# A change to a kernel

A Trainium2 kernel in raw Bass. Each change is traced through the code before it is run; then its result is given, and at the end why.

## The inputs

From the reference program:

~~~python
kernel_name = 'mk_adj_preln_d1_adj_r2_1bf779'
_drawn_inputs = setup_inputs
def setup_inputs(seed: int=0):
    np.random.seed(seed)
    _w = jnp.asarray
    def _rec_inputs():
        import jax
        import jax.numpy as jnp
        _gk = jax.random.key(seed)
        x = 0.0002141 + 1 * jax.random.normal(jax.random.fold_in(_gk, 1), (128, 64, 384), jnp.float32)
        _a = jax.random.bernoulli(jax.random.fold_in(_gk, 2), 0.125, (128, 64, 64))
        _a = jnp.logical_or(_a, jnp.swapaxes(_a, -1, -2))
        _a = jnp.logical_or(_a, jnp.eye(64, dtype=bool))
        adj = _a.astype(jnp.int32)
        return (x, adj)
    x, adj = _rec_inputs()
    def _L0_gnn_setup():
        import jax, jax.numpy as jnp
        import numpy as np
        B, S, HID, DEP, DS, NTYPES = (8, 128, 384, 64, 384, 45)
        NEG = -1000000000.0
        key = jax.random.key(seed)
        ks = jax.random.split(key, 10)
        sc = lambda fan_in: 1.0 / np.sqrt(fan_in)
        return {'h': jax.random.normal(ks[0], (B, S, HID), dtype=jnp.float32), 'dep_type_matrix': jax.random.randint(ks[1], (B, S, S), 0, NTYPES), 'dep_emb_table': jax.random.normal(ks[2], (NTYPES, DEP), dtype=jnp.float32), 'W1_w': jax.random.normal(ks[3], (HID + DEP, DS), dtype=jnp.float32) * sc(HID + DEP), 'W1_b': jnp.zeros((DS,), dtype=jnp.float32), 'W2_w': jax.random.normal(ks[4], (HID + DEP, DS), dtype=jnp.float32) * sc(HID + DEP), 'W2_b': jnp.zeros((DS,), dtype=jnp.float32), 'gcn_w': jax.random.normal(ks[5], (HID, HID), dtype=jnp.float32) * sc(HID), 'gcn_b': jnp.zeros((HID,), dtype=jnp.float32), 'Wo_w': jax.random.normal(ks[6], (DS, HID), dtype=jnp.float32) * sc(DS), 'Wo_b': jnp.zeros((HID,), dtype=jnp.float32)}
    _L0_gnn_all = _L0_gnn_setup()
    _L0_gnn_in = {k: v for k, v in _L0_gnn_all.items() if k in ('dep_emb_table', 'W1_w', 'W1_b', 'W2_w', 'W2_b', 'gcn_w', 'gcn_b', 'Wo_w', 'Wo_b')}
    del _L0_gnn_all
    return {'x': x, 'adj': adj, 'L0_gnn_dep_emb_table': _L0_gnn_in['dep_emb_table'], 'L0_gnn_W1_w': _L0_gnn_in['W1_w'], 'L0_gnn_W1_b': _L0_gnn_in['W1_b'], 'L0_gnn_W2_w': _L0_gnn_in['W2_w'], 'L0_gnn_W2_b': _L0_gnn_in['W2_b'], 'L0_gnn_gcn_w': _L0_gnn_in['gcn_w'], 'L0_gnn_gcn_b': _L0_gnn_in['gcn_b'], 'L0_gnn_Wo_w': _L0_gnn_in['Wo_w'], 'L0_gnn_Wo_b': _L0_gnn_in['Wo_b']}
def setup_inputs(seed=0):
    import zlib
    import numpy as np
    out = dict(_drawn_inputs(seed))
    spreads = {'L0_gnn_W1_b': (0.0, 0.1),
     'L0_gnn_W2_b': (0.0, 0.1),
     'L0_gnn_gcn_b': (0.0, 0.1),
     'L0_gnn_Wo_b': (0.0, 0.1)}
    factors = {}
    for name, (base, spread) in spreads.items():
        noise = np.random.default_rng([zlib.crc32(name.encode()), seed]).standard_normal(out[name].shape)
        drawn = base * np.exp(spread * noise) if base else spread * noise
        out[name] = jnp.asarray(drawn.astype(out[name].dtype))
    for name, factor in factors.items():
        out[name] = (out[name] * factor).astype(out[name].dtype)
    return out
~~~

## The kernel

This version passes the check below. Parts that the changes do not touch are left out, as marked.

~~~python
import concourse.bass as bass
from concourse import mybir
from contextlib import ExitStack
def gnn_layer_program(nc, x, adj, emb, W1, b1, W2, b2, gcn_w, gcn_b, Wo, bo, out):
    f32, f16, i32 = mybir.dt.float32, mybir.dt.float16, mybir.dt.int32
    ALU, ACT, AX = mybir.AluOpType, mybir.ActivationFunctionType, mybir.AxisListType
    ABSMAX, MAX = bass.bass_isa.ReduceOp.absmax, bass.bass_isa.ReduceOp.max
    P = 128
    GRAPHS, S, D = x.shape
    NT, DE = emb.shape
    DC = D // P
    KT = 4
    GT = P // S
    N = KT * P
    HALF = GRAPHS // GT // 2
    NSUP = GRAPHS * S // N
    EDGE = 1
    EPS = 1e-5
    HIDDEN = 2.0 ** 100
    H_SCALE = 2.0 ** 10
    W_TOP = 2.0 ** 13
    PROJ = 2.0 ** -18
    A_SCALE = 2.0 ** 14
    Z_DOWN = 2.0 ** -14
    Y_SCALE = H_SCALE * PROJ
    S_SCALE = Y_SCALE * H_SCALE
    TINY = 2.0 ** -40
    EXP_MASK = 0x7F800000
    EXP_FLIP = 254 << 23
    COEF_STEPS = 20
    TYPED = range(EDGE + 1, NT)
# ... lines 32 to 35 left out
    with ctx:
        def sb(name, shape, dt=f32):
            return ctx.enter_context(nc.sbuf_tensor(name, shape, dt))
        def sem(name):
            return ctx.enter_context(nc.semaphore(name))
# ... lines 41 to 50 left out
        bo_all = sb("bo_all", [P, 1, D])
# ... lines 52 to 58 left out
        QUARTERS = 4
# ... lines 60 to 66 left out
        scale = sb("scale", [P, 3])
        warm = sb("warm", [P, 1])
        exp_scale = sb("exp_scale", [P, 1])
        exp_nscale = sb("exp_nscale", [P, 1])
# ... lines 71 to 81 left out
        x_all = sb("x_all", [P, NSUP, KT, D])
        adj_all = sb("adj_all", [P, NSUP * KT, S], i32)[:, :, :]
        bias_all = adj_all.bitcast(f32)
        w1_raw, w2_raw, w1T, w2T = (x_all[:, NSUP - 4 + n, 0:DC, :] for n in range(4))
        m_raw = x_all[:, NSUP - 5, 0:DC, :]
        stats6 = sb("stats6", [P, KT, 6])
        var_d = sb("var_d", [P, KT])[:, :]
# ... lines 89 to 108 left out
        scores = sb("scores", [P, KT, S])
        row_max = sb("row_max", [P, KT])
        exp_bias = sb("exp_bias", [P, KT])
        row_sum = sb("row_sum", [P, KT])
        row_inv = sb("row_inv", [P, KT])
# ... lines 114 to 120 left out
        excess = z32[:, :, :].rearrange("p c n -> p (c n)")[:, 0:2 * HALF // QUARTERS * S]\
                 .rearrange("p (t j) -> p t j", j=S)
        ty_x, ty_h, ty_hT_flat, ty_misc = (x_all[:, NSUP - 8 + n, :, :].rearrange("p k d -> p (k d)")
                                           for n in range(4))
        ty_x = ty_x.rearrange("p (k d) -> p k d", k=KT)
# ... lines 126 to 144 left out
        bank = [ctx.enter_context(nc.psum_tensor(f"bank{i}", [P, 512], f32)) for i in range(8)]
        G_BANK, Z_BANK, HG_BANK, T_BANK, O_BANK = (1, 2, 0), (3, 4, 5), (1, 2, 0, 3), (4, 5, 0), (1, 2, 3, 4)
        LAST_Z_BANK = (5, 0, 6)
        score_bank = bank[6][:, :].rearrange("p (k g j) -> p k g j", k=KT, g=GT)
        attT_bank = bank[7][:, :].bitcast(f16)[:, 0:N].rearrange("p (k g i) -> p k g i", k=KT, g=GT)
        names = """score_copied summed masked hg_moved attT_copied last_z_split attT_cleared ident16_made weighted
# ... lines 151 to 154 left out
            m_scale_ready m_high m_split gw_high gw_split gw_vector wo_high wo_split first_rows_done
            top_types top_types_all types_known consts_made bias_made stats_ready coef_ready h_ready t_done
            t_high t_split g_done g_copied g_high g_split hg_done hg_high hg_split dot_done s_done scored
            maxed exp_bias_ready exp_done inverted att_ready attT_done attT_high z_done z_copied z_high
            z_split o_done o_added x_biased stored ty_emb_loaded ty_pe_setup ty_dve_setup ty_free ty_loaded
            ty_stats_ready ty_coef_ready ty_h_ready ty_t_done ty_hT_ready ty_rows_done ty_rows_ready
            ty_staged ty_column_done ty_dve_step ty_equal_done ty_term_done ty_added ty_base_made row_ready""".split()
        sems = {n: sem(n) for n in names}
        (score_copied, summed, masked, hg_moved, attT_copied, last_z_split, attT_cleared, ident16_made, weighted,
# ... lines 164 to 167 left out
         m_scale_ready, m_high, m_split, gw_high, gw_split, gw_vector, wo_high, wo_split, first_rows_done,
         top_types, top_types_all, types_known, consts_made, bias_made, stats_ready, coef_ready, h_ready, t_done,
         t_high, t_split, g_done, g_copied, g_high, g_split, hg_done, hg_high, hg_split, dot_done, s_done,
         scored, maxed, exp_bias_ready, exp_done, inverted, att_ready, attT_done, attT_high, z_done, z_copied,
         z_high, z_split, o_done, o_added, x_biased, stored, ty_emb_loaded, ty_pe_setup, ty_dve_setup, ty_free,
         ty_loaded, ty_stats_ready, ty_coef_ready, ty_h_ready, ty_t_done, ty_hT_ready, ty_rows_done,
         ty_rows_ready, ty_staged, ty_column_done, ty_dve_step, ty_equal_done, ty_term_done, ty_added,
         ty_base_made, row_ready) = [sems[n] for n in names]
        block = ctx.enter_context(nc.Block())
        LAST = NSUP - 1
        SC_M, SC_WO, SC_GCN = 0, 1, 2
        MOVES = 16 * 2 * GT
        def typed(eng):
            eng.wait_ge(types_known, 1)
            return eng.If(eng.value_load(has_types[0:1, 0:1], min_val=0, max_val=1))
        @block.sync
        def _(sp):
            def load_x(s):
                sp.dma_start(x_all[:, s, :, :], x_rows[s, :, :, :]).then_inc(x_loaded, 16)
            def store_out(s):
                sp.wait_ge(o_added, KT * (s + 1))
                sp.dma_start(out_rows[s, :, :, :], x_all[:, s, :, :]).then_inc(stored, 16)
            def move_hg(s):
                sp.wait_ge(hg_split, KT * (s + 1))
                if not isinstance(s, int) or s >= 1:
                    sp.wait_ge(z_done, DC * s)
                for g in range(GT):
                    rows = slice(g * S, (g + 1) * S)
                    sp.dma_start(hg_parts[0:S, :, g, :], hg_lo[rows, :, :]).then_inc(hg_moved, 16)
                    sp.dma_start(hg_parts[S:2 * S, :, g, :], hg_hi[rows, :, :]).then_inc(hg_moved, 16)
# ... lines 198 to 226 left out
            for k in range(KT):
                sp.wait_ge(o_added, KT * LAST + k + 1)
                sp.dma_start(out_rows[LAST, :, k, :], x_all[:, LAST, k, :]).then_inc(stored, 16)
            sp.wait_ge(stored, 16 * (LAST + KT))
        @block.gpsimd
        def _(pool):
            nc.gpsimd.memset(e_col[:, :], 1.0).then_inc(e_one, 1)
            nc.gpsimd.memset(ident[:, :], 0.0).then_inc(ident_zeroed, 1)
            nc.gpsimd.memset(ones[:, :], 1.0).then_inc(ones_made, 1)
            pool.wait_ge(ident_zeroed, 1)
            nc.gpsimd.affine_select(out=ident[:, :], in_=ident[:, :], compare_op=ALU.not_equal, fill=1.0,
                                    base=0, pattern=[[-1, P]], channel_multiplier=1).then_inc(ident_made, 1)
            nc.gpsimd.memset(attT_hi[:, :, :, :], 0.0).then_inc(attT_cleared, 1)
            def coefficients(s, stats, mul, add, counted):
                mean_e, mean_o, m2_e, m2_o = (stats[:, :, n] for n in (1, 4, 2, 5))
                done = 0
                def step(dst, in0, in1, op):
                    nonlocal done
                    if done:
                        pool.wait_ge(counted, COEF_STEPS * s + done)
                    nc.gpsimd.tensor_tensor(dst, in0, in1, op).then_inc(counted, 1)
                    done += 1
                step(root_sq, mean_e, mean_o, ALU.subtract)
                step(root_sq, root_sq, root_sq, ALU.mult)
                step(root_sq, root_sq, const["spread"], ALU.mult)
                step(var_d, m2_e, m2_o, ALU.add)
                step(var_d, var_d, root_sq, ALU.add)
                step(var_d, var_d, const["d_eps"], ALU.add)
                step(root, var_d, const["minus_half"], ALU.pow)
                step(var_d, var_d, const["minus_half"], ALU.mult)
                for _ in range(2):
                    step(root_sq, root, root, ALU.mult)
                    step(root_sq, root_sq, var_d, ALU.mult)
                    step(root_sq, root_sq, const["three_halves"], ALU.add)
                    step(root, root, root_sq, ALU.mult)
                step(mul, root, const["h_scale"], ALU.mult)
                step(root_sq, mean_e, mean_o, ALU.add)
                step(root_sq, root_sq, mul, ALU.mult)
                step(add, root_sq, const["minus_half"], ALU.mult)
                assert done == COEF_STEPS
            def main_coefficients(s):
                pool.wait_ge(stats_ready, s + 1)
                if not isinstance(s, int) or s >= 1:
                    pool.wait_ge(h_ready, KT * s)
                coefficients(s, stats6, ln_mul, ln_add, coef_ready)
            pool.dma_start(bo_all[:, 0, :], bo.partition_broadcast(P)).then_inc(bo_loaded, 16)
            def g_low_parts(s):
                for c in range(DC):
                    pool.wait_ge(g_high, DC * s + c + 1)
                    nc.gpsimd.tensor_tensor(g_parts[:, c, :, 1, :], g_graphs[:, c, :, :], g_parts[:, c, :, 0, :],
                                            ALU.subtract).then_inc(g_split, 1)
            for n, value in enumerate(const_values.values()):
                nc.gpsimd.memset(const_all[:, n, :], value)
            ins = nc.gpsimd.memset(minus_edge[:, :], -float(EDGE))
            ins.then_inc(consts_made, 1)
            pool.wait_ge(consts_made, 1)
            pool.wait_ge(ident_made, 1)
            nc.gpsimd.tensor_copy(ident16[:, :], ident[:, :]).then_inc(ident16_made, 1)
            main_coefficients(0)
            pool.wait_ge(weight_peaks, 1)
            nc.gpsimd.partition_all_reduce(peak_all[:, DC + 2:DC + 3], peak_part[:, DC + 2:DC + 3], P,
                                           ABSMAX).then_inc(weight_peaks_all, 1)
            pool.wait_ge(m_peaks, DC + 1)
            nc.gpsimd.partition_all_reduce(peak_all[:, 0:DC + 1], peak_part[:, 0:DC + 1], P,
                                           ABSMAX).then_inc(m_peaks_all, 1)
            main_coefficients(1)
            pool.wait_ge(top_types, QUARTERS)
            nc.gpsimd.partition_all_reduce(top_all[:, :], top_type[:, :], P, MAX).then_inc(top_types_all, 1)
            nc.gpsimd.tensor_scalar(bias_all[:, :, :], adj_all[:, :, :], -float(EDGE), HIDDEN,
                                    ALU.add, ALU.mult).then_inc(bias_made, 1)
            with typed(pool):
                with pool.Fori(0, NSUP) as s:
                    pool.wait_ge(ty_stats_ready, s + 1)
                    coefficients(s, ty_stats6, ty_ln_mul, ty_ln_add, ty_coef_ready)
                pool.wait_ge(ty_free, NSUP + 1)
            pool.wait_ge(wo_peak, 1)
            nc.gpsimd.partition_all_reduce(peak_all[:, DC + 1:DC + 2], peak_part[:, DC + 1:DC + 2], P,
                                           ABSMAX).then_inc(wo_peak_all, 1)
            pool.wait_ge(bo_loaded, 16)
            def iteration(s, prev=True, cur=True, nxt2=True):
                if cur and prev:
                    g_low_parts(s)
                if prev:
                    for c in (range(DC) if cur else (1,)):
                        pool.wait_ge(z_high, DC * (s - 1) + c + 1)
                        nc.gpsimd.tensor_tensor(z_lo[:, c, :], z32[:, c, :], z_hi[:, c, :],
                                                ALU.subtract).then_inc(z_split, 1)
                if nxt2:
                    main_coefficients(s + 2)
                if cur:
                    pool.wait_ge(h_ready, KT * (s + 1))
                    nc.gpsimd.tensor_tensor(x_all[:, s, :, :], x_all[:, s, :, :],
                                            bo_all[:, :, :].broadcast_to([P, KT, D]),
                                            ALU.add).then_inc(x_biased, 1)
            iteration(0, prev=False)
            iteration(1)
            with pool.Fori(2, LAST - 1) as s:
                iteration(s)
            iteration(LAST - 1, nxt2=False)
            iteration(LAST, nxt2=False)
            iteration(LAST + 1, cur=False, nxt2=False)
        @block.scalar
        def _(act):
            act.dma_start(w2_raw, W2[0:D, :].rearrange("(c p) e -> p c e", p=P)).then_inc(w2_loaded, 16)
            act.wait_ge(e_one, 1)
            act.dma_start(e_col[0:DE, :], emb[EDGE, :].rearrange("(k o) -> k o", o=1)).then_inc(e_loaded, 16)
            act.dma_start(w1_dep[0:DE, :], W1[D:D + DE, :]).then_inc(dep_loaded, 16)
            act.dma_start(w1_dep[DE:DE + 1, :], b1.rearrange("(o e) -> o e", o=1)).then_inc(dep_loaded, 16)
            act.dma_start(w2_dep[0:DE, :], W2[D:D + DE, :]).then_inc(dep_loaded, 16)
            act.dma_start(w2_dep[DE:DE + 1, :], b2.rearrange("(o e) -> o e", o=1)).then_inc(dep_loaded, 16)
            act.wait_ge(ones_made, 1)
            nc.scalar.activation(warm[:, :], ones[:, 0:1], ACT.Exp)
            def normalise(s):
                act.wait_ge(coef_ready, COEF_STEPS * (s + 1))
                if not isinstance(s, int) or s >= 1:
                    act.wait_ge(t_done, DC * s)
                for k in range(KT):
                    nc.scalar.activation(h_tok[:, k, :], x_all[:, s, k, :], ACT.Relu, bias=ln_add[:, k:k + 1],
                                         scale=ln_mul[:, k:k + 1]).then_inc(h_ready, 1)
            def transposed_high(s):
                if not isinstance(s, int) or s >= 1:
                    act.wait_ge(s_done, s)
                for c in range(DC):
                    act.wait_ge(t_done, DC * s + c + 1)
                    nc.scalar.activation(hT_hi[:, c, :], bank[T_BANK[c]][:, :], ACT.Copy).then_inc(t_high, 1)
            def g_chunk_out(s, c):
                act.wait_ge(g_done, DC * s + c + 1)
                nc.scalar.activation(g32[:, c, :], bank[G_BANK[c]][:, :], ACT.Identity,
                                     bias=pair_bias[:, c:c + 1], scale=PROJ).then_inc(g_copied, 1)
            def hg_high_part(s, k):
                act.wait_ge(hg_done, KT * s + k + 1)
                nc.scalar.activation(hg_hi[:, k, :], bank[HG_BANK[k]][:, 0:D], ACT.Copy,
                                     scale=PROJ).then_inc(hg_high, 1)
            def types_excess(n):
                if n == 0:
                    act.wait_ge(consts_made, 1)
                    act.wait_ge(adj_loaded, 16)
                if n == QUARTERS // 2:
                    act.wait_ge(adj_rest_loaded, 16)
                size = 2 * HALF // QUARTERS
                if n:
                    act.wait_ge(top_types, n)
                nc.scalar.activation(excess, adj_all[:, n * size:(n + 1) * size, :], ACT.Relu,
                                     bias=minus_edge[:, 0:1], accum_out=top_type[:, n:n + 1]).then_inc(top_types, 1)
            for c in range(DC):
                act.wait_ge(w_transposed, c + 1)
                nc.scalar.activation(w1T[:, c, :], bank[c][:, 0:D], ACT.Copy).then_inc(w_copied, 1)
            for c in range(DC):
                if c == DC - 1:
                    normalise(0)
                act.wait_ge(m_done, c + 1)
                nc.scalar.activation(m_raw[:, c, :], bank[c][:, 0:D], ACT.Copy).then_inc(m_copied, 1)
            act.wait_ge(weight_scales_ready, 1)
            for c in range(DC):
                nc.scalar.activation(gw_hi[:, c, 0:D], gcn_raw[:, c, 0:D], ACT.Copy,
                                     scale=scale[:, SC_GCN:SC_GCN + 1]).then_inc(gw_high, 1)
            transposed_high(0)
            types_excess(0)
# ... lines 385 to 387 left out
            for c in range(DC):
                nc.scalar.activation(m_hi[:, c, :], m_raw[:, c, :], ACT.Copy,
                                     scale=scale[:, SC_M:SC_M + 1]).then_inc(m_high, 1)
            nc.scalar.activation(gw_hi[:, :, D], pair_vec[:, 1, :], ACT.Copy,
                                 scale=scale[:, SC_M:SC_M + 1]).then_inc(gw_high, 1)
            for k in range(1, KT):
                hg_high_part(0, k)
# ... lines 395 to 400 left out
            with typed(act):
                with act.Fori(0, NSUP) as s:
                    act.wait_ge(ty_coef_ready, COEF_STEPS * (s + 1))
                    for k in range(KT):
                        ins = nc.scalar.activation(ty_h[:, k, :], ty_x[:, k, :], ACT.Relu,
                                                   bias=ty_ln_add[:, k:k + 1], scale=ty_ln_mul[:, k:k + 1])
                    ins.then_inc(ty_h_ready, 1)
                act.wait_ge(ty_free, NSUP + 1)
            def iteration(s, prev=True, prev2=True, cur=True, nxt=True, nxt2=True):
                z_bank = Z_BANK if cur else LAST_Z_BANK
                for c in range(DC):
                    if cur and prev:
                        act.wait_ge(g_split, DC * (s - 1) + c + 1)
                        g_chunk_out(s, c)
                    if c == (0 if prev2 else DC - 1) and prev:
                        act.wait_ge(attT_done, s)
                        if prev2:
                            act.wait_ge(z_done, DC * (s - 1))
                        nc.scalar.activation(attT_parts[:, :, :, :], attT_bank[:, :, :, :],
                                             ACT.Copy).then_inc(attT_copied, 1)
                if prev and not prev2:
                    act.wait_ge(wo_scale_ready, 1)
                    nc.scalar.activation(wo_hi[:, :, :], wo_raw[:, :, :], ACT.Copy,
                                         scale=scale[:, SC_WO:SC_WO + 1]).then_inc(wo_high, 1)
                if prev:
                    for c in range(DC):
                        act.wait_ge(z_done, DC * (s - 1) + c + 1)
                        if prev2:
                            act.wait_ge(z_split, DC * (s - 2) + c + 1)
                        nc.scalar.activation(z32[:, c, :], bank[z_bank[c]][:, :], ACT.Relu,
                                             bias=gcn_bias[:, c:c + 1], scale=Z_DOWN).then_inc(z_copied, 1)
                if cur and prev:
                    act.wait_ge(z_done, DC * s)
                    if prev2:
                        for k in range(KT):
                            hg_high_part(s, k)
                    else:
                        hg_high_part(s, 0)
                        hg_high_part(s, 1)
                        normalise(s + 1)
                        hg_high_part(s, 2)
                        hg_high_part(s, 3)
                if cur:
                    act.wait_ge(s_done, s + 1)
                    for part in range(2):
                        for g in range(GT):
                            nc.scalar.activation(score_parts[g * S:(g + 1) * S, part, :, :],
                                                 score_bank[part * S:(part + 1) * S, :, g, :],
                                                 ACT.Copy).then_inc(score_copied, 1)
                if nxt:
                    transposed_high(s + 1)
                if cur:
                    act.wait_ge(exp_bias_ready, s + 1)
                    for k in range(KT):
                        nc.scalar.activation(scores[:, k, :], scores[:, k, :], ACT.Exp,
                                             bias=exp_bias[:, k:k + 1], scale=exp_scale[:, 0:1],
                                             accum_out=row_sum[:, k:k + 1]).then_inc(exp_done, 1)
                if nxt2 and prev:
                    normalise(s + 2)
            iteration(0, prev=False, prev2=False)
            iteration(1, prev2=False)
            with act.Fori(2, LAST - 1) as s:
                iteration(s)
            iteration(LAST - 1, nxt2=False)
            iteration(LAST, nxt=False, nxt2=False)
            iteration(LAST + 1, cur=False, nxt=False, nxt2=False)
        @block.vector
        def _(dve):
            def statistics(s):
                dve.wait_ge(x_loaded, 16 * (s + 1))
                if not isinstance(s, int) or s >= 1:
                    dve.wait_ge(coef_ready, COEF_STEPS * s)
                for k in range(KT):
                    ins = nc.vector.bn_stats(stats6[:, k, :], x_all[:, s, k, :])
                ins.then_inc(stats_ready, 1)
            def transposed_low(s):
                for c in range(DC):
                    dve.wait_ge(t_high, DC * s + c + 1)
                    nc.vector.tensor_tensor(hT_lo[:, c, :], bank[T_BANK[c]][:, :], hT_hi[:, c, :],
                                            ALU.subtract).then_inc(t_split, 1)
            def magnitude(col, tensor, axis, counted):
                nc.vector.tensor_reduce(peak_part[:, col:col + 1], tensor, axis, ALU.max,
                                        apply_absolute_value=True).then_inc(counted, 1)
            def scales(lo, hi, base):
                dve.wait_ge(scale_step, base)
                nc.vector.tensor_scalar(peak_bits[:, lo:hi], peak[:, lo:hi].bitcast(i32), EXP_MASK, None,
                                        ALU.bitwise_and).then_inc(scale_step, 1)
                dve.wait_ge(scale_step, base + 1)
                nc.vector.tensor_scalar(flip_bits[:, lo:hi], peak_bits[:, lo:hi], -1.0, float(EXP_FLIP),
                                        ALU.mult, ALU.add).then_inc(scale_step, 1)
                nc.vector.tensor_scalar(unscale[:, lo:hi], peak_bits[:, lo:hi].bitcast(f32), 1.0 / W_TOP, None,
                                        ALU.mult).then_inc(scale_step, 1)
                dve.wait_ge(scale_step, base + 3)
                nc.vector.tensor_scalar(scale[:, lo:hi], flip_bits[:, lo:hi].bitcast(f32), W_TOP, None,
                                        ALU.mult).then_inc(scale_step, 1)
                dve.wait_ge(scale_step, base + 4)
            def low_part(low, raw, high, col):
                return nc.vector.scalar_tensor_tensor(low, raw, scale[:, col:col + 1], high,
                                                      ALU.mult, ALU.subtract)
            def hg_low_part(s, k):
                dve.wait_ge(hg_high, KT * s + k + 1)
                if not isinstance(s, int) or s >= 1:
                    dve.wait_ge(hg_moved, MOVES * s)
                nc.vector.scalar_tensor_tensor(hg_lo[:, k, :], bank[HG_BANK[k]][:, 0:D], PROJ,
                                               hg_hi[:, k, :], ALU.mult, ALU.subtract).then_inc(hg_split, 1)
# ... lines 506 to 509 left out
            dve.wait_ge(e_loaded, 16)
            nc.vector.tensor_copy(e_wide[:, :], e_col[:, :].broadcast_to([DE + 1, P])).then_inc(e_widened, 1)
            dve.wait_ge(gcn_loaded, 16)
            dve.wait_ge(gcn_b_loaded, 16)
            magnitude(DC + 2, gcn_raw[:, :, :], AX.XY, weight_peaks)
            def dot(out_col, rows, vector):
                if dots_made[0]:
                    dve.wait_ge(dot_done, dots_made[0])
                nc.vector.tensor_tensor_reduce(out=product[:, :], in0=rows, in1=vector, scale=1.0, scalar=0.0,
                                               op0=ALU.mult, op1=ALU.add, accum_out=out_col).then_inc(dot_done, 1)
                dots_made[0] += 1
            dots_made = [0]
# ... lines 522 to 527 left out
            dve.wait_ge(weight_peaks_all, 1)
            nc.vector.tensor_scalar(peak[:, SC_GCN:SC_GCN + 1], peak_all[:, DC + 2:DC + 3], TINY, None,
                                    ALU.max).then_inc(scale_step, 1)
            scales(SC_GCN, SC_GCN + 1, 1)
            nc.vector.tensor_scalar(gcn_bias[:, :], gcn_raw[:, :, D], scale[:, SC_GCN:SC_GCN + 1], Y_SCALE,
                                    ALU.mult, ALU.mult).then_inc(weight_scales_ready, 1)
            dve.wait_ge(q_copied, 1)
# ... lines 535 to 548 left out
            dve.wait_ge(scale_step, 6)
            nc.vector.tensor_scalar(peak[:, SC_M:SC_M + 1], peak[:, SC_M:SC_M + 1], TINY, None,
                                    ALU.max).then_inc(scale_step, 1)
            scales(SC_M, SC_M + 1, 7)
            nc.vector.tensor_scalar(pair_bias[:, :], pair_vec[:, 0, :], scale[:, SC_M:SC_M + 1], Y_SCALE,
                                    ALU.mult, ALU.mult).then_inc(m_scale_ready, 1)
            nc.vector.tensor_scalar(exp_scale[:, :], unscale[:, SC_M:SC_M + 1], 1.0 / S_SCALE, None, ALU.mult)
            nc.vector.tensor_scalar(exp_nscale[:, :], unscale[:, SC_M:SC_M + 1], -1.0 / S_SCALE, None, ALU.mult)
            statistics(1)
            hg_low_part(0, 0)
# ... lines 559 to 563 left out
            def g_high_part(s, c):
                dve.wait_ge(g_copied, DC * s + c + 1)
                nc.vector.tensor_copy(g_parts[:, c, :, 0, :], g_graphs[:, c, :, :]).then_inc(g_high, 1)
            def first_g(c):
                g_high_part(0, c)
                dve.wait_ge(g_high, c + 1)
                nc.vector.tensor_tensor(g_parts[:, c, :, 1, :], g_graphs[:, c, :, :], g_parts[:, c, :, 0, :],
                                        ALU.subtract).then_inc(g_split, 1)
# ... lines 572 to 575 left out
            dve.wait_ge(dot_done, 2 * DC + 1)
            nc.vector.tensor_scalar(pq_scaled[:, :], pq_all[:, :], scale[:, SC_M:SC_M + 1], S_SCALE,
                                    ALU.mult, ALU.mult).then_inc(scale_step, 1)
            first_g(0)
            dve.wait_ge(top_types_all, 1)
            nc.vector.tensor_reduce(top_one[:, :], top_all[:, :], AX.X, ALU.max).then_inc(top_types, 1)
            dve.wait_ge(top_types, QUARTERS + 1)
            nc.vector.tensor_scalar(has_types[:, :], top_one[:, :], 0.0, None,
                                    ALU.is_gt).then_inc(types_known, 1)
            first_g(1)
# ... lines 586 to 588 left out
            with typed(dve):
# ... lines 590 to 602 left out
                for n in range(2):
                    for c in range(DC):
                        at = (n * DC + c) * NT
                        nc.vector.tensor_scalar(ty_vec[:, n, c, :], bank[6][:, at:at + NT],
                                                pair_vec[:, n, c:c + 1], scale[:, SC_M:SC_M + 1],
                                                ALU.subtract, ALU.mult).then_inc(ty_dve_step, 1)
                nc.vector.tensor_scalar(ty_pq[:, :], bank[7][:, 0:NT], pq_all[:, 0:1], scale[:, SC_M:SC_M + 1],
                                        ALU.subtract, ALU.mult).then_inc(ty_dve_step, 1)
                for t in range(NT):
                    ins = nc.vector.memset(ty_value[:, t:t + 1], float(t))
                ins.then_inc(ty_dve_step, 1)
                dve.wait_ge(ty_dve_step, 2 * DC + 5)
                nc.vector.tensor_scalar(ty_vec[:, :, :, :], ty_vec[:, :, :, :], Y_SCALE, None,
                                        ALU.mult).then_inc(ty_dve_step, 1)
                nc.vector.tensor_scalar(ty_pq[:, :], ty_pq[:, :], S_SCALE, None, ALU.mult).then_inc(ty_dve_step, 1)
                dve.wait_ge(ty_dve_step, 2 * DC + 7)
                dve.wait_ge(bias_made, 1)
                nc.vector.sem_inc(ty_free, 1)
                with dve.Fori(0, NSUP) as s:
                    dve.wait_ge(ty_loaded, 32 * (s + 1))
                    here = bias_all[:, bass.ds(KT * s, KT), :]
                    nc.vector.tensor_scalar(here, ty_types, 1.0, -1.0, ALU.min, ALU.add).then_inc(ty_base_made, 1)
                    dve.wait_ge(ty_base_made, 2 * s + 1)
                    nc.vector.tensor_scalar(here, here, HIDDEN, None, ALU.mult).then_inc(ty_base_made, 1)
                    for k in range(KT):
                        ins = nc.vector.bn_stats(ty_stats6[:, k, :], ty_x[:, k, :])
# ... lines 629 to 634 left out
                    nc.vector.tensor_tensor(ty_row[:, :, :],
                                            bank[7][:, 0:KT * NT].rearrange("p (k t) -> p k t", k=KT),
                                            ty_pq[:, :].unsqueeze(1).broadcast_to([P, KT, NT]),
                                            ALU.add).then_inc(ty_rows_ready, 1)
                    with dve.Fori(TYPED.start, TYPED.stop) as t:
                        n = len(TYPED) * s + t - TYPED.start
                        nc.vector.tensor_copy(ty_stage, ty_vec[:, 0, :, bass.ds(t, 1)].broadcast_to([P, DC, P]))\
                          .then_inc(ty_staged, 1)
                        nc.vector.tensor_scalar(ty_equal, ty_types, ty_value[:, bass.ds(t, 1)], None,
                                                ALU.is_equal).then_inc(ty_equal_done, 1)
                        dve.wait_ge(ty_rows_ready, s + 1)
                        dve.wait_ge(ty_base_made, 2 * s + 2)
                        dve.wait_ge(ty_column_done, n + 1)
                        dve.wait_ge(ty_equal_done, n + 1)
                        for g in range(GT):
                            rows = slice(g * S, (g + 1) * S)
                            for k in range(KT):
                                at = k * P + g * S
                                nc.vector.scalar_tensor_tensor(
                                    ty_term[rows, k, :], bank[4][rows, at:at + S], ty_row[rows, k, bass.ds(t, 1)],
                                    ty_equal[rows, k, :], ALU.add, ALU.mult).then_inc(ty_term_done, 1)
                        dve.wait_ge(ty_term_done, GT * KT * (n + 1))
                        nc.vector.tensor_tensor(here, ty_term, here, ALU.add).then_inc(ty_added, 1)
                        dve.wait_ge(ty_added, n + 1)
                    nc.vector.sem_inc(ty_free, 1)
            def attention_high(s, prev2=True):
                dve.wait_ge(attT_copied, s)
                if prev2:
                    dve.wait_ge(z_done, DC * (s - 1))
                else:
                    dve.wait_ge(attT_cleared, 1)
                for g in range(GT):
                    nc.vector.tensor_copy(attT_hi[g * S:(g + 1) * S, :, g, :],
                                          attT_parts[0:S, :, g, :]).then_inc(attT_high, 1)
            def z_high_part(s, c):
                dve.wait_ge(z_copied, DC * s + c + 1)
                nc.vector.tensor_copy(z_hi[:, c, :], z32[:, c, :]).then_inc(z_high, 1)
            def add_output(s, tiles):
                dve.wait_ge(x_biased, s + 1)
                for k in tiles:
                    dve.wait_ge(o_done, KT * s + k + 1)
                    nc.vector.scalar_tensor_tensor(x_all[:, s, k, :], bank[O_BANK[k]][:, 0:D],
                                                   out_scale[:, 0:1], x_all[:, s, k, :],
                                                   ALU.mult, ALU.add).then_inc(o_added, 1)
            def iteration(s, prev=True, prev2=True, cur=True, nxt=True, nxt2=True):
                for c in range(DC):
                    if cur and prev:
                        if c == 0:
                            dve.wait_ge(s_done, s)
                        g_high_part(s, c)
                    if c == (0 if prev2 else DC - 1) and prev:
                        attention_high(s, prev2)
                if prev and not prev2:
                    dve.wait_ge(wo_high, 1)
                    low_part(wo_lo[:, :, :], wo_raw[:, :, :], wo_hi[:, :, :], SC_WO).then_inc(wo_split, 1)
                if prev:
                    for c in range(DC):
                        if prev2 and c == 0:
                            dve.wait_ge(o_done, KT * (s - 1))
                        z_high_part(s - 1, c)
                if nxt2 and (prev2 or not prev):
                    statistics(s + 2)
                if cur:
                    if prev:
                        for k in range(KT):
                            dve.wait_ge(hg_high, KT * s + k + 1)
                            nc.vector.tensor_scalar(row_term[:, k:k + 1], bank[HG_BANK[k]][:, D:D + 1], Y_SCALE,
                                                    pq_scaled[:, 0:1], ALU.mult, ALU.add).then_inc(row_ready, 1)
                            hg_low_part(s, k)
                    else:
                        dve.wait_ge(first_rows_done, 1)
                        dve.wait_ge(scale_step, 12)
                        nc.vector.tensor_scalar(row_term[:, :], bank[7][:, 0:KT], Y_SCALE, pq_scaled[:, 0:1],
                                                ALU.mult, ALU.add).then_inc(row_ready, KT)
                    if prev and not prev2:
                        statistics(s + 2)
                    if not prev:
                        transposed_low(1)
                    if not prev:
                        dve.wait_ge(bias_made, 1)
                    dve.wait_ge(row_ready, KT * (s + 1))
                    for k in range(KT):
                        nc.vector.tensor_scalar(masks[:, k, :], bias_all[:, KT * s + k, :], row_term[:, k:k + 1],
                                                None, ALU.add).then_inc(masked, 1)
                    dve.wait_ge(score_copied, 2 * GT * (s + 1))
                    nc.vector.tensor_tensor(scores[:, :, :], score_parts[:, 0, :, :], score_parts[:, 1, :, :],
                                            ALU.add).then_inc(summed, 1)
                    dve.wait_ge(summed, s + 1)
                    dve.wait_ge(masked, KT * (s + 1))
                    nc.vector.tensor_tensor(scores[:, :, :], scores[:, :, :], masks[:, :, :],
                                            ALU.add).then_inc(scored, 1)
                    dve.wait_ge(scored, s + 1)
                    nc.vector.tensor_reduce(row_max[:, :], scores[:, :, :], AX.X, ALU.max).then_inc(maxed, 1)
                    dve.wait_ge(maxed, s + 1)
                    nc.vector.tensor_scalar(exp_bias[:, :], row_max[:, :], exp_nscale[:, 0:1], None,
                                            ALU.mult).then_inc(exp_bias_ready, 1)
                if nxt and prev:
                    transposed_low(s + 1)
                early = 1 if nxt else 2
                if prev:
                    add_output(s - 1, range(early))
                if not prev:
                    dve.wait_ge(wo_peak_all, 1)
                    nc.vector.tensor_scalar(peak[:, SC_WO:SC_WO + 1], peak_all[:, DC + 1:DC + 2], TINY, None,
                                            ALU.max).then_inc(scale_step, 1)
                    scales(SC_WO, SC_WO + 1, 13)
                    nc.vector.tensor_scalar(out_half[:, :], unscale[:, SC_GCN:SC_GCN + 1], 1.0 / Y_SCALE, None,
                                            ALU.mult).then_inc(wo_scale_ready, 1)
                    dve.wait_ge(wo_scale_ready, 1)
                    nc.vector.tensor_scalar(out_scale[:, :], out_half[:, :], unscale[:, SC_WO:SC_WO + 1], None,
                                            ALU.mult).then_inc(scale_step, 1)
                if cur:
                    dve.wait_ge(exp_done, KT * (s + 1))
                    nc.vector.reciprocal(row_inv[:, :], row_sum[:, :]).then_inc(inverted, 1)
                    dve.wait_ge(inverted, s + 1)
                    nc.vector.tensor_tensor(att[:, :, :], scores[:, :, :],
                                            row_inv[:, :].unsqueeze(2).broadcast_to([P, KT, S]),
                                            ALU.mult).then_inc(weighted, 1)
                    dve.wait_ge(weighted, s + 1)
                    if prev:
                        dve.wait_ge(attT_done, s)
                    nc.vector.tensor_scalar(att_parts[:, :, 0, :], att[:, :, :], A_SCALE, None,
                                            ALU.mult).then_inc(att_high, 1)
                    dve.wait_ge(att_high, s + 1)
                    nc.vector.scalar_tensor_tensor(att_parts[:, :, 1, :], att[:, :, :], A_SCALE,
                                                   att_parts[:, :, 0, :], ALU.mult, ALU.subtract)\
                      .then_inc(att_ready, 1)
                if prev and nxt:
                    add_output(s - 1, range(early, KT))
            def last_aggregation():
                attention_high(LAST + 1)
                add_output(LAST - 1, range(2, KT))
                dve.wait_ge(o_done, KT * LAST)
                for c in (0, 1):
                    z_high_part(LAST, c)
                z_low_part(0)
                z_high_part(LAST, 2)
                z_low_part(2)
            def z_low_part(c):
                dve.wait_ge(z_high, DC * LAST + c + 1)
                nc.vector.tensor_tensor(z_lo[:, c, :], z32[:, c, :], z_hi[:, c, :],
                                        ALU.subtract).then_inc(last_z_split, 1)
# ... lines 777 to 785 left out
        def _(pe):
            def split_product(dst, left, right, before=None):
                last = None
                for c in range(DC):
                    if before:
                        before(c)
                    (lh, ll), (rh, rl) = left(c), right(c)
                    nc.tensor.matmul(dst, lh, rh, start=(c == 0), stop=False)
                    nc.tensor.matmul(dst, lh, rl, start=False, stop=False)
                    last = nc.tensor.matmul(dst, ll, rh, start=False, stop=(c == DC - 1))
                return last
            def hg_read(tiles):
                pe.wait_ge(hg_split, tiles)
# ... lines 799 to 818 left out
            def transposes(s, prev=True, after_g=False):
                pe.wait_ge(h_ready, KT * (s + 1))
                for c in range(DC):
                    if prev and c < 2:
# ... lines 823 to 831 left out
            def scores_of(s):
                for k in range(KT):
                    for g in range(GT):
                        cols = slice(k * P + g * S, k * P + (g + 1) * S)
                        for d in range(DC):
                            for n, part in enumerate((hT_hi, hT_lo)):
                                last = nc.tensor.matmul(score_bank[:, k, g, :], g_parts[:, d, GT * k + g, :, :],
                                                        part[:, d, cols], start=(d == 0 and n == 0),
                                                        stop=(d == DC - 1 and n == 1))
                last.then_inc(s_done, 1)
            def g_chunk(c, before=None):
                split_product(bank[G_BANK[c]][:, :],
                              lambda d: (m_hi[:, d, c * P:(c + 1) * P], m_lo[:, d, c * P:(c + 1) * P]),
                              lambda d: (hT_hi[:, d, :], hT_lo[:, d, :]), before).then_inc(g_done, 1)
            pe.wait_ge(m_copied, DC)
            transposes(0, prev=False)
            def chunk_ready(s):
                def wait(d):
                    if isinstance(s, int) and s == 0:
                        pe.wait_ge(gw_split, d + 1)
                    pe.wait_ge(t_split, DC * s + d + 1)
                return wait
            for k in range(KT):
                rows = slice(k * P, (k + 1) * P)
                split_product(bank[HG_BANK[k]][:, 0:D],
                              lambda d: (hT_hi[:, d, rows], hT_lo[:, d, rows]),
                              lambda d: (gw_hi[:, d, 0:D], gw_lo[:, d, 0:D]),
                              chunk_ready(0) if k == 0 else None).then_inc(hg_done, 1)
            for c in range(DC):
                hg_read(c + 1)
                g_chunk(c, (lambda d: pe.wait_ge(m_split, d + 1)) if c == 0 else None)
            with typed(pe):
                pe.wait_ge(ty_emb_loaded, 16)
# ... lines 865 to 913 left out
            transposes(1, prev=False, after_g=True)
            def iteration(s, prev2=True, cur=True, nxt=True):
                def transposed_attention():
                    pe.wait_ge(att_ready, s)
                    if prev2:
                        pe.wait_ge(attT_high, GT * (s - 1))
                        pe.wait_ge(attT_copied, s - 1)
                    else:
                        pe.wait_ge(ident16_made, 1)
                    for k in range(KT):
                        last = nc.tensor.transpose(attT_bank[:, k, :, :], att_parts[:, k, :, :], ident16[:, :])
                    last.then_inc(attT_done, 1)
                def hg_tile(k):
                    rows = slice(k * P, (k + 1) * P)
                    if k < DC:
                        pe.wait_ge(g_copied, DC * s + k + 1)
                    else:
                        pe.wait_ge(z_copied, DC * (s - 1) + 1)
                    split_product(bank[HG_BANK[k]][:, 0:D + 1],
                                  lambda d: (hT_hi[:, d, rows], hT_lo[:, d, rows]),
                                  lambda d: (gw_hi[:, d, :], gw_lo[:, d, :])).then_inc(hg_done, 1)
                early = 0 if prev2 else 2
                for c in range(DC):
                    if cur:
                        if c < 2 and prev2:
                            pe.wait_ge(o_added, KT * (s - 2) + c + 1)
                        g_chunk(c, chunk_ready(s) if c == 0 else None)
                    if c == 0 and prev2:
                        transposed_attention()
# ... lines 943 to 1010 left out
_INS = ['x', 'adj', 'L0_gnn_dep_emb_table', 'L0_gnn_W1_w', 'L0_gnn_W1_b', 'L0_gnn_W2_w', 'L0_gnn_W2_b',
        'L0_gnn_gcn_w', 'L0_gnn_gcn_b', 'L0_gnn_Wo_w', 'L0_gnn_Wo_b']
def kernel(**inputs):
# ... lines 1014 to 1019 left out
    for name in _INS:
        a = _np.ascontiguousarray(inputs[name])
        arrays[f"in_{name}_dram"] = a
        args.append(nc.dram_tensor(f"in_{name}_dram", a.shape, _mybir.dt.from_np(a.dtype), kind="ExternalInput").ap())
    shape = inputs['x'].shape
    args.append(nc.dram_tensor("out_0_dram", shape, _mybir.dt.float32, kind="ExternalOutput").ap())
# ... lines 1026 to 1029 left out
~~~

## The check

Each version is built for the chip and then run in the instruction-level simulator with its race detector on. The run must end, and the outputs must be finite and agree with the reference within bounds. A version can fail by a data race, a semaphore race, a deadlock, NaN or inf, wrong values, a read of memory that it has not written, or a refusal by the build. The simulator fills memory that was never written with NaN and refuses most reads of bytes that still belong to an earlier tile.

## Change 1, to the kernel above

~~~diff
--- before.py
+++ after.py
@@ -304,6 +304,11 @@
                                            ABSMAX).then_inc(wo_peak_all, 1)
             pool.wait_ge(bo_loaded, 16)
             def iteration(s, prev=True, cur=True, nxt2=True):
+                if cur:
+                    pool.wait_ge(h_ready, KT * (s + 1))
+                    for k in range(KT):
+                        nc.gpsimd.tensor_tensor(x_all[:, s, k, :], x_all[:, s, k, :], bo_all[:, 0, :],
+                                                ALU.add).then_inc(x_biased, 1)
                 if cur and prev:
                     g_low_parts(s)
                 if prev:
@@ -313,11 +318,6 @@
                                                 ALU.subtract).then_inc(z_split, 1)
                 if nxt2:
                     main_coefficients(s + 2)
-                if cur:
-                    pool.wait_ge(h_ready, KT * (s + 1))
-                    nc.gpsimd.tensor_tensor(x_all[:, s, :, :], x_all[:, s, :, :],
-                                            bo_all[:, :, :].broadcast_to([P, KT, D]),
-                                            ALU.add).then_inc(x_biased, 1)
             iteration(0, prev=False)
             iteration(1)
             with pool.Fori(2, LAST - 1) as s:
@@ -450,6 +450,9 @@
                 if nxt:
                     transposed_high(s + 1)
                 if cur:
+                    act.wait_ge(maxed, s + 1)
+                    nc.scalar.activation(exp_bias[:, :], row_max[:, :], ACT.Copy,
+                                         scale=exp_nscale[:, 0:1]).then_inc(exp_bias_ready, 1)
                     act.wait_ge(exp_bias_ready, s + 1)
                     for k in range(KT):
                         nc.scalar.activation(scores[:, k, :], scores[:, k, :], ACT.Exp,
@@ -670,8 +673,8 @@
                 dve.wait_ge(z_copied, DC * s + c + 1)
                 nc.vector.tensor_copy(z_hi[:, c, :], z32[:, c, :]).then_inc(z_high, 1)
             def add_output(s, tiles):
-                dve.wait_ge(x_biased, s + 1)
                 for k in tiles:
+                    dve.wait_ge(x_biased, KT * s + k + 1)
                     dve.wait_ge(o_done, KT * s + k + 1)
                     nc.vector.scalar_tensor_tensor(x_all[:, s, k, :], bank[O_BANK[k]][:, 0:D],
                                                    out_scale[:, 0:1], x_all[:, s, k, :],
@@ -725,9 +728,6 @@
                                             ALU.add).then_inc(scored, 1)
                     dve.wait_ge(scored, s + 1)
                     nc.vector.tensor_reduce(row_max[:, :], scores[:, :, :], AX.X, ALU.max).then_inc(maxed, 1)
-                    dve.wait_ge(maxed, s + 1)
-                    nc.vector.tensor_scalar(exp_bias[:, :], row_max[:, :], exp_nscale[:, 0:1], None,
-                                            ALU.mult).then_inc(exp_bias_ready, 1)
                 if nxt and prev:
                     transposed_low(s + 1)
                 early = 1 if nxt else 2
~~~

### Trace

1. The diff, hunk by hunk.
 - Pool `iteration`: the `bo_all` add into `x_all[:, s]` moves from the end to the front and becomes four adds, one per `k`. `x_biased` rises by KT=4 per `s` instead of 1.
 - ACT `iteration`: a wait on `maxed`, then a Copy from `row_max` to `exp_bias` scaled by `exp_nscale`, incrementing `exp_bias_ready`.
 - DVE `add_output`: one wait `x_biased >= s + 1` becomes a wait `KT * s + k + 1` per tile.
 - DVE `iteration`: the `maxed` wait and the `tensor_scalar` that wrote `exp_bias` are removed.

2. Sizes: GRAPHS=128, S=64, N=512, NSUP=16, LAST=15, GT=2, DC=3. No buffer is added or enlarged. `x_biased` ends at 64 instead of 16.

3. Can the early wait `pool.wait_ge(h_ready, KT * (s + 1))` block Pool before something ACT needs?
 - s=0 wants 4, from `normalise(0)`, which needs `coef_ready` 20. Pool issued `main_coefficients(0)` long before.
 - s=1 wants 8. Pool iteration 0 has already waited for this in `main_coefficients(2)`, through `h_ready, KT * s` with s=2.
 - A middle trip, s=7, wants 32, and `main_coefficients(8)` in trip 6 already waited for 32.
 - s=14 wants 60, already met inside trip 13 by `main_coefficients(15)`.
 - s=15 wants 64, from `normalise(15)` at the end of ACT iteration 13. Its coefficients came from Pool iteration 13. ACT iteration 13 needs `g_split` for s=12 and `z_split` for s=11, both made by Pool iterations up to 13.
 The moved wait therefore never needs work that Pool issues after it.

4. Who else touches `x_all[:, s]` before the earlier add?
 - DVE `bn_stats` reads it, then `stats_ready`, Pool coefficients, `coef_ready` and ACT `normalise(s)` follow. All four ACT reads increment `h_ready`, so 4*(s+1) covers both readers.
 - The x load is ordered ahead by `x_loaded, 16 * (s + 1)` in `statistics`.
 - The scratch views on slots 8 to 15 (`ty_x`, `m_raw`, `w1_raw` and the rest) occupy x slots before their real data. The statistics of a slot wait for its load, so the add stays behind the load. The order of each load after its scratch use lies in left-out SP lines and is not altered.
 - `bo_all` is covered by `pool.wait_ge(bo_loaded, 16)` ahead of every call.

5. Are the four adds legal? `x_all[:, s, k, :]` and `bo_all[:, 0, :]` are both [128, 384] f32 in SBUF. Pool touches no PSUM here. The Trainium skill's GPSIMD page warns that consecutive Pool instructions are no barrier between the Q7 cores when one reads another core's partitions. Each add reads and writes the same partitions, and the four tiles are disjoint. The following `g_low_parts`, `z_lo` and coefficient steps touch other buffers, so the warning does not bite.

6. Does `add_output` count correctly?
 - s=0, k=0 waits for 1 and k=3 waits for 4.
 - s=7, k=2 waits for 31: 28 from seven earlier trips, plus three tiles.
 - s=15, k=3 waits for 64, the final value.
 Only Pool increments it, on completion of each add in tile order, so the count names the tile. The printed tail calls `add_output(LAST - 1, ...)`. Lines 777 to 785 are left out, so the call for LAST is not seen.

7. Can the new order deadlock DVE? DVE needs the bias for s-1 in iteration s. Pool issues it at the front of iteration s-1, before waiting for `g_high` or `z_high`. It now arrives earlier in Pool's stream, so no cycle can come from it. `g_low_parts` is only delayed behind an add whose wait is already satisfiable.

8. Are the ACT Copy operands valid? `row_max` and `exp_bias` are [128, 4] f32 in SBUF, and the scale is a [128,1] pointer. The Trainium skill's ScalarE page gives `func(scale * in + bias)` with per-partition scale pointers, and lists copy as filler in every table set. The product equals the removed multiply. Self edges in `adj` keep an unmasked entry in each row, so the maximum is not pushed to 2^100.

9. Is `exp_nscale` written before ACT reads it? DVE writes it without an increment right after `exp_scale`. The first `maxed` increment is from a much later DVE instruction, after several DVE waits. The skill calls the DVE queue strict FIFO but warns that the pipeline flush alone is no visibility fence for adjacent instructions. Here the read is on ACT behind the later instruction's completion semaphore, with `statistics(1)` and many other DVE operations between. This closes the cross-engine RAW.

10. Does ACT read a stale `exp_bias` after its own write? The Copy increments `exp_bias_ready`, and `act.wait_ge(exp_bias_ready, s + 1)` stands before the first Exp. For s=0 the value is exactly 1; for s=15 it is 16. ACT is now the only printed incrementer, so no double count arises, and its Copy stands above that wait, so no self-deadlock arises.

11. Can ACT overwrite `exp_bias` under earlier Exp reads? The Copy of s=1 waits `maxed >= 2`. That reduction is in DVE iteration 1, after DVE iteration 0 waited `exp_done, 4`. All four Exps of s=0 are therefore complete. At s=15 the same chain uses 60 `exp_done`.

12. Can DVE overwrite `row_max` while ACT copies it? The reduction of s+1 follows `dve.wait_ge(exp_done, KT * (s + 1))`, and the Exps waited for the Copy through `exp_bias_ready`. The WAR is closed.

13. What did the removed DVE wait on `maxed` protect? It protected DVE's own multiply, which read the `row_max` that the reduction had just written, and that multiply is gone; Exp overwrites `scores`, which the reduction reads, and for that ACT now waits for `maxed` itself. That reduction followed `scored`, so the add into `scores` is complete too. DVE next runs `transposed_low`, `add_output` or the WO scales, none touching `row_max`, `exp_bias` or `scores`. Its own next use of `scores` is behind `exp_done`.

14. Could ACT's wait on `maxed` form a cycle? It sits where ACT already waited for `exp_bias_ready`, which depended on `maxed`. DVE reaches the reduction using `score_copied`, `hg_high` and `t_high` work that ACT issues before this point. The dependency set shrinks.

15. Weighing. No fault follows from the printed lines. The riskiest new access is ACT's read and rewrite around `row_max` and `exp_bias`. It is closed by `act.wait_ge(maxed, s + 1)`, the self wait on `exp_bias_ready`, and DVE's `exp_done` wait. The moved bias is closed by `h_ready`. Remaining doubt is an unseen wait in the left-out tails using the old `x_biased` unit. The forecast is that the version passes.

Verdict before the run: it passes the check (chance of passing: 90 in 100).

### Result

The version passed the check. It also gave the right result on a Trainium2 chip.

## Why change 1 passed

A near version deadlocked:

~~~text
DeadlockException: Deadlock detected!
simulate(): machine quiescent with 41 timeline(s) still parked — deadlock:
  core 0 I-1500: parked on SemWait { wait: SyncWait { sync_type: semaphore, id: 173, ant_name: Some("exp_done"), wait_mode: sem_ge_imm, wait_value: Some(4), wait_reg: None }, receive_overhead_ns: 7 }
  core 0 I-2345: parked on SemWait { wait: SyncWait { sync_type: semaphore, id: 162, ant_name: Some("g_copied"), wait_mode: sem_ge_imm, wait_value: Some(4), wait_reg: None }, receive_overhead_ns: 29 }
[cut]
~~~

From that version to this one:

~~~diff
--- before.py
+++ after.py
@@ -451,4 +451,7 @@
                     transposed_high(s + 1)
                 if cur:
+                    act.wait_ge(maxed, s + 1)
+                    nc.scalar.activation(exp_bias[:, :], row_max[:, :], ACT.Copy,
+                                         scale=exp_nscale[:, 0:1]).then_inc(exp_bias_ready, 1)
                     act.wait_ge(exp_bias_ready, s + 1)
                     for k in range(KT):
~~~

`exp_bias` changes owner, and this handoff could most easily have broken. DVE loses its multiply and its `exp_bias_ready` increment. ACT still stands at `act.wait_ge(exp_bias_ready, s + 1)` before the Exps.

The new ACT Copy with `.then_inc(exp_bias_ready, 1)` supplies the only printed increment. It stands above that wait, so the count is 1 at s=0 and 16 at s=15. `act.wait_ge(maxed, s + 1)` orders it behind the row maximum. DVE's `dve.wait_ge(exp_done, KT * (s + 1))` keeps the next reduction off `row_max` until the Exps, and so the Copy, are done.

The near version lacks exactly these ACT lines. Nothing printed then raises `exp_bias_ready`, ACT stops at s=0, and no Exp over `scores` runs. I-1500, parked on `exp_done` >= 4, is likely DVE in `iteration(0)`. The wait on `g_copied` >= 4 is likely PE's `hg_tile(0)` for s=1, since 3*1 + 0 + 1 = 4, and ACT makes that copy only in its next iteration.

The deciding rule comes from the code and fits the message: a wait needs an increment that can be reached without passing that wait.

The bias move holds too. Each add waits for `h_ready` 4(s+1), and `add_output` waits for its own tile's count.

The trace in hindsight. The forecast was right. Step 10 decided it, with step 14 ruling out a cycle through `maxed` and steps 11 and 12 closing the reuse of `exp_bias` and `row_max`.

Step 8 is loose about the sign in "the maximum is not pushed to 2^100": `bias_made`'s operation computes (`adj` - 1) * `HIDDEN`, so a non-edge gets -2^100 and an edge 0. The conclusion that a self edge keeps the row maximum finite and ordinary stands.

Step 6 rested on left-out lines for the `add_output` call of `LAST`, and step 4 on left-out SP lines for the loads. The passing run settles the doubt about an old `x_biased` unit in the tail as far as the check sees it, and the chip run gave the right result.

To carry over. When a computation moves from one engine to another, check that its semaphore increment moves with it and stands above every wait on that count in the new engine's stream, and that the old engine's ordering waits have a counterpart.
